# A change to a kernel

A Trainium2 kernel in Tile for eight cores. Each change is traced through the code before it is run; then its result is given, and at the end why.

## The inputs

From the reference program:

~~~python
kernel_name = 'mk_rec_standalone_d1_rec_r8_6adf0b'
_drawn_inputs = setup_float32
def setup_float32(seed: int=0):
    np.random.seed(seed)
    _w = jnp.asarray
    def _rec_inputs():
        import jax
        import jax.numpy as jnp
        _rk = jax.random.key(0)
        r_x = -0.000611745 + 1.00059 * jax.random.normal(jax.random.fold_in(_rk, 1), (512, 39, 64), jnp.float32)
        return r_x
    r_x = _rec_inputs()
    def _L0_rec_setup():
        import jax, jax.numpy as jnp
        import numpy as np
        B, M, D = (1024, 39, 64)
        H1, H2 = (128, 128)
        def _cin_forward(x, Ws):
            x0 = x
            h = x
            outs = []
            for W in Ws:
                h = jnp.einsum('bid,bjd,ijh->bhd', x0, h, W)
                outs.append(h)
            out = jnp.concatenate(outs, axis=1)
            return out.sum(axis=-1)
        key = jax.random.key(0)
        kx, k0, k1 = jax.random.split(key, 3)
        x = jax.random.normal(kx, (B, M, D), dtype=jnp.float32)
        W0 = jax.random.uniform(k0, (M, M, H1), minval=-0.05, maxval=0.05, dtype=jnp.float32)
        W1 = jax.random.uniform(k1, (M, H1, H2), minval=-0.05, maxval=0.05, dtype=jnp.float32)
        return {'x': x, 'W0': W0, 'W1': W1}
    _L0_rec_all = _L0_rec_setup()
    _L0_rec_in = {k: v for k, v in _L0_rec_all.items() if k in ('W0', 'W1')}
    del _L0_rec_all
    return {'r_x': r_x, 'L0_rec_W0': _L0_rec_in['W0'], 'L0_rec_W1': _L0_rec_in['W1']}
def setup_float32(seed=0):
    import zlib
    import numpy as np
    out = dict(_drawn_inputs(seed))
    spreads = {}
    factors = {}
    for name, (base, spread) in spreads.items():
        noise = np.random.default_rng([zlib.crc32(name.encode()), seed]).standard_normal(out[name].shape)
        drawn = base * np.exp(spread * noise) if base else spread * noise
        out[name] = jnp.asarray(drawn.astype(out[name].dtype))
    for name, factor in factors.items():
        out[name] = (out[name] * factor).astype(out[name].dtype)
    return out
def setup_inputs():
    return {k: jnp.asarray(v).astype(jnp.bfloat16) for k, v in setup_float32(0).items()}
~~~

## The kernel

This version passes the check below.

~~~python
import concourse.bass as bass
import concourse.tile as tile
from concourse import mybir
BF = mybir.dt.bfloat16
F32 = mybir.dt.float32
NB, M, D, H = 64, 39, 64, 128
XW = 60
NQ = 800
GT = 4
NG = 8
NS = 20
def input_shard_spec():
    return {"r_x": (("core_a", "core_b", "hbm"), None, None)}
def mkap(base, off, dims):
    return bass.AP(base.tensor, base.offset + off, [list(base.ap[0])] + [list(d) for d in dims])
ORDER = """
d:512 d:512 d:512 d:448 xm0:pe xe0:act d:512 d:320 xm1:pe p0.0:dve xe1:act p0.1:dve p0.2:dve p1.0:dve d:512 d:512 d:512 d:128
T0.0:pe p1.1:dve wa0:pe p0.3:dve te0.0:act p1.2:dve d:256 d:256 wa2:pe p0.4:dve we0:act wa1:pe p1.3:dve we2:act T0.1:pe p1.4:dve
xm2:pe we1:dve te0.1:act T0.2:pe xe2:dve d:256 d:256 wt0:pe te0.2:act p2.0:dve wt1:pe wv0:act T1.0:pe p2.1:dve wv1:act T1.1:pe
T1.2:pe te1.0:act p2.2:dve d:256 xm3:pe G0.0:pe te1.2:act p2.3:dve te1.1:act p2.4:dve T2.0:pe xe3:act ge0:dve te2.0:act T2.1:pe
p4.0:dve G1.0:pe te2.1:act p4.1:dve T2.2:pe p4.2:dve ge1:act T3.0:pe te2.2:act T3.1:pe xm4:pe te3.0:act p4.3:dve T3.2:pe G2.0:pe
xe4:dve te3.1:act p4.4:dve te3.2:act T4.0:pe ge2:dve T5.0:pe te4.0:act p6.0:dve T4.1:pe G3.0:pe te5.0:dve te4.1:act T4.2:pe
ge3:dve T5.1:pe te4.2:act p6.1:dve T5.2:pe te5.1:act W0:pe p6.2:dve te5.2:act G4.0:pe Wv0:act p6.3:dve p6.4:dve S0:pe ge4:act
T6.0:pe so0:act T7.0:pe te6.0.1:act te6.0.0:dve T6.1:pe G5.0:pe te7.0.1:act te7.0.0:dve te6.1.0:act te6.1.1:act T7.1:pe ge5:dve
T6.2:pe T7.2:pe te7.1.1:dve te7.1.0:act G6.0:pe te6.2:act te7.2:dve G7.0:pe G6.1:pe G7.1:pe G6.2:pe G7.2:pe ge6:dve ge7:act W1:pe
Wv1:act S1:pe so1:act
"""
def emit_all(tc, tasks, dummy):
    with tc.manual_schedule(engines={mybir.EngineType.PE, mybir.EngineType.DVE, mybir.EngineType.Activation}):
        for tok in ORDER.split():
            name, eng = tok.split(":")
            if name == "d":
                dummy(int(eng))
            else:
                tasks[name].emit(eng)
def kernel(tc, ins, outs):
    nc = tc.nc
    x, w0, w1 = ins["r_x"], ins["L0_rec_W0"], ins["L0_rec_W1"]
    out = outs[0]
    ALU = mybir.AluOpType
    COPY = mybir.ActivationFunctionType.Copy
    with (
        tc.sbuf_pool(name="const", bufs=1) as cp,
        tc.sbuf_pool(name="pp", bufs=3) as pp,
        tc.sbuf_pool(name="tp", bufs=4) as tp,
        tc.psum_pool(name="pst", bufs=3) as pst,
        tc.psum_pool(name="psg", bufs=1) as psg,
        tc.psum_pool(name="pss", bufs=1) as pss,
    ):
        xi = cp.tile([M, NB, D], BF, name="xi")
        wab = cp.tile([2 * M, M, H], BF, name="wab")
        w1s = cp.tile([H, M, H], BF, name="w1s")
        def xdma(eng, lo, hi):
            eng.dma_start(out=xi[:, lo:hi, :], in_=x[lo:hi, :, :].rearrange("b i d -> i b d"))
        xdma(nc.sync, 0, 8)
        xdma(nc.scalar, 8, 16)
        nc.sync.dma_start(out=wab[0:M, :, :], in_=w0[:, :, :])
        nc.sync.dma_start(out=wab[M:2 * M, 0:16, :], in_=w0[0:16, :, :].rearrange("a b h -> b a h"))
        nc.sync.dma_start(out=wab[M:2 * M, 16:39, :], in_=w0[16:39, :, :].rearrange("a b h -> b a h"))
        xdma(nc.sync, 16, 32)
        xdma(nc.sync, 32, 64)
        nc.sync.dma_start(out=w1s[:, :, :], in_=w1[:, :, :].rearrange("i j h -> j i h"))
        sel = cp.tile([2 * M, 58], BF, name="sel")
        nc.gpsimd.memset(sel[:], 0.0)
        for k in range(3):
            nc.gpsimd.affine_select(out=sel[:], in_=sel[:], pattern=[[1, 58]], compare_op=ALU.not_equal, fill=1.0, base=M * k - 19, channel_multiplier=-1)
        ident = cp.tile([128, 128], BF, name="ident")
        nc.gpsimd.memset(ident[:], 1.0)
        nc.gpsimd.affine_select(out=ident[:], in_=ident[:], pattern=[[1, 128]], compare_op=ALU.is_equal, fill=0.0, base=0, channel_multiplier=-1)
        stk = cp.tile([128, 32], BF, name="stk")
        nc.gpsimd.tensor_copy(stk[0:32, :], ident[0:32, 0:32])
        for k in range(1, 4):
            nc.gpsimd.tensor_copy(stk[32 * k:32 * k + 32, :], ident[32 * k:32 * k + 32, 32 * k:32 * k + 32])
        dm = cp.tile([128, 512], BF, name="dm")
        nc.vector.memset(dm[:].bitcast(mybir.dt.uint32), 0)
        xl = cp.tile([128, 32, XW], BF, name="xl")
        nc.vector.memset(xl[:, :, 58:60], 1.0)
        wq = cp.tile([128, NQ], BF, name="wq")
        nc.gpsimd.memset(wq[:, 640:800], 0.0)
        CS = [0, 128, 256, 384, 512, 640, 672]
        ws = cp.tile([128, 7, H], BF, name="ws")
        nc.gpsimd.memset(ws[:, 6, :], 0.0)
        gsb = cp.tile([128, 40, NB], BF, name="gsb")
        def evac(eng, dst, src):
            if eng == "act":
                nc.scalar.activation(dst, src, COPY)
            else:
                nc.vector.tensor_copy(dst, src)
        def evc(n):
            return {"act": (61 + n) / 1200.0 + 0.02, "dve": (62 + n) / 960.0 + 0.02}
        tasks = []
        class Task:
            def __init__(self, name, engs, prio, deps, emit, at=0.0, takes=None, frees=()):
                self.name, self.engs, self.prio, self.deps, self.emit = name, engs, prio, [d for d in deps if d], emit
                self.at, self.takes, self.frees, self.end, self.eng = at, takes, frees, None, None
                tasks.append(self)
        st = {}
        SEM = 0.12
        xev = {}
        for k, (t0, n, at) in enumerate(((0, 4, 11.05), (4, 4, 11.5), (8, 8, 15.3), (16, 8, 16.2), (24, 8, 16.2))):
            def mm(eng, t0=t0, n=n, k=k):
                ps = pss.tile([128, 8, 64], F32, name="ps_s")
                st["x", k] = ps
                for j in range(n):
                    t = t0 + j
                    nc.tensor.matmul(ps[:, j, 0:58], lhsT=xi[:, 2 * t:2 * t + 2, :].rearrange("p b d -> p (b d)"), rhs=sel[0:M, :], start=True, stop=True)
            def ev(eng, t0=t0, n=n, k=k):
                evac(eng, xl[:, t0:t0 + n, 0:58], st["x", k][:, 0:n, 0:58])
            g = t0 // 4
            m = Task(f"xm{k}", {"pe": 0.05 * n}, g - 3.0, [], mm, at=at, takes="pss")
            e = Task(f"xe{k}", evc(58 * n), g - 3.0, [m], ev, frees=("pss",))
            for t in range(t0, t0 + n):
                xev[t // 4] = e
        wadd = []
        wjobs = (((0, 1), "pst"), ((2, 3), "pst"), ((4,), "pss"))
        wm_b = []
        for k, (cs, pool) in enumerate(wjobs):
            def mb(eng, k=k, cs=cs, pool=pool):
                ps = st["w", k] = pst.tile([128, 2, 512], F32, name="ps_t") if pool == "pst" else pss.tile([128, 1, 512], F32, name="ps_s")
                for j, c in enumerate(cs):
                    for il in range(8 if c < 4 else 7):
                        nc.tensor.matmul(ps[:, j, 64 * il:64 * il + 58], lhsT=wab[:, 8 * c + il, :], rhs=sel[:, :], start=True, stop=True)
            def ev(eng, k=k, cs=cs):
                ps, n, c0 = st["w", k], len(cs), cs[0]
                ni = 8 if c0 < 4 else 7
                o = 19 + 8 * c0
                evac(eng, mkap(wq[:], c0 * 160 + 8, [[160, n], [8, NS - 1], [1, ni]]), mkap(ps[:, 0, :], o - 1, [[520, n], [-1, NS - 1], [65, ni]]))
                d0, s0 = mkap(wq[:], c0 * 160, [[160, n], [1, ni]]), mkap(ps[:, 0, :], o, [[520, n], [65, ni]])
                if eng == "act":
                    nc.scalar.activation(d0, s0, COPY, scale=0.5)
                else:
                    nc.vector.tensor_scalar_mul(d0, s0, 0.5)
            n = len(cs)
            m2 = Task(f"wa{k}", {"pe": 0.25 * n}, -3, [], mb, at=13.65 if k == 0 else 14.9, takes=pool)
            c1, c2 = evc(152 * n), evc(8 * n)
            wadd.append(Task(f"we{k}", {e: c1[e] + c2[e] for e in c1}, -3, [m2], ev, frees=(pool,)))
        wt, wsv = [], []
        for k, (a, b) in enumerate(((0, 4), (4, 7))):
            def wtm(eng, k=k, a=a, b=b):
                ps = st["wt", k] = pst.tile([128, 2, 512], F32, name="ps_t")[:, 0, 0:256].bitcast(BF).rearrange("p (c h) -> p c h", c=4) if k == 0 else pss.tile([128, 4, 128], BF, name="ps_s")
                for c in range(a, b):
                    nc.tensor.transpose(ps[:, c - a, :], wq[:, CS[c]:CS[c] + 128], ident[:, :])
            def wse(eng, k=k, a=a, b=b):
                ps = st["wt", k]
                if k == 0:
                    evac(eng, ws[:, 0:4, :], ps[:, 0:4, :])
                else:
                    evac(eng, ws[:, 4:6, :], ps[:, 0:2, :])
                    evac(eng, ws[96:128, 6, :], ps[96:128, 2, :])
            pool = "pst" if k == 0 else "pss"
            m = Task(f"wt{k}", {"pe": 0.1 * (b - a)}, -3, wadd, wtm, takes=pool)
            wsv.append(Task(f"wv{k}", evc(512), -3, [m], wse, frees=(pool,)))
        BATCH = {0: 1, 1: 1, 2: 2, 4: 2, 6: 2}
        pt = {}
        npend = {}
        for g0, n in BATCH.items():
            for k in range(5):
                def pr(eng, g0=g0, n=n, k=k):
                    if k == 0:
                        st["P", g0] = pp.tile([128, 8, NQ], BF, name="P")
                    xb = 19 + g0 * GT * XW + 8 * k
                    nc.vector.tensor_tensor(mkap(st["P", g0][:], 160 * k, [[NQ, n * GT], [8, NS], [1, 8]]),
                                            mkap(xl[:], xb, [[XW, n * GT], [0, NS], [1, 8]]),
                                            mkap(xl[:], xb, [[XW, n * GT], [-1, NS], [1, 8]]), ALU.mult)
                prev = pt.get((g0, k - 1))
                pt[g0, k] = Task(f"p{g0}.{k}", {"dve": (66 + n * GT * 80) / 960.0}, g0 - 2.5, [xev[g0], xev[g0 + n - 1], prev], pr,
                                 takes="pp" if k == 0 else None)
        gev = {}
        for g in range(NG):
            g0 = max(k for k in BATCH if k <= g)
            te = []
            tms = []
            for part, (a, b) in enumerate(((0, 3), (3, 6), (6, 7))):
                pool = "pst"
                def tm(eng, g=g, g0=g0, a=a, b=b, part=part):
                    if part == 0:
                        st["T", g] = tp.tile([128, 7, 2, GT, 40], BF, name="T")
                    P = st["P", g0]
                    ps = pst.tile([128, 2, 512], F32, name="ps_t")
                    st["t", g, part] = ps
                    for t in range(GT):
                        for c in range(a, b):
                            for h in range(2):
                                o = (c - a) * 160 + t * 40
                                nc.tensor.matmul(ps[:, h, o:o + 40], lhsT=P[64 * h:64 * h + 64, (g - g0) * GT + t, CS[c]:CS[c] + 128],
                                                 rhs=xl[64 * h:64 * h + 64, g * GT + t, 19:59], start=True, stop=True)
                def tv(eng, g=g, a=a, b=b, part=part):
                    n = b - a
                    evac(eng, st["T", g][:, a:b, :, :, :].rearrange("p c h t i -> p h c (t i)"),
                         st["t", g, part][:, :, 0:160 * n].rearrange("p h (c f) -> p h c f", c=n))
                m = Task(f"T{g}.{part}", {"pe": 0.30 if part < 2 else 0.1}, g + part * 0.01, [pt[g0, 2 if part == 0 else 4], tms[-1] if tms else None], tm, at=13.65,
                         takes=pool, frees=(("pp",) if part == 2 and (g == NG - 1 or g + 1 in BATCH) else ()))
                tms.append(m)
                if g >= 6 and part < 2:
                    def tvh(eng, h, g=g, a=a, b=b, part=part):
                        n = b - a
                        evac(eng, st["T", g][:, a:b, h, :, :].rearrange("p c t i -> p c (t i)"),
                             st["t", g, part][:, h, 0:160 * n].rearrange("p (c f) -> p c f", c=n))
                    te.append([Task(f"te{g}.{part}.{h}", evc(160 * (b - a)), g + part * 0.01, [m], lambda eng, h=h, f=tvh: f(eng, h), frees=((pool, 0.5),)) for h in range(2)])
                else:
                    te.append([Task(f"te{g}.{part}", evc(320 * (b - a)), g + part * 0.01, [m], tv, frees=((pool, 1),))])
            def gm(eng, g=g, part=0):
                T = st["T", g]
                if part == 0:
                    st["G", g] = (psg.tile([128, 512], F32, name="ps_g") if g % 2 == 0 else pss.tile([128, 512], F32, name="ps_s"))[:, 0:320].rearrange("p (h t i) -> p h t i", h=2, t=GT)
                ps = st["G", g]
                for c in ((0, 1, 2), (3, 4, 5), (6,))[part]:
                    nc.tensor.matmul(ps[:, :, :, :].rearrange("p h t i -> p (h t i)"), lhsT=ws[:, c, :],
                                     rhs=T[:, c, :, :, :].rearrange("p h t i -> p (h t i)"), start=c == 0, stop=c == 6)
            def gv(eng, g=g):
                evac(eng, mkap(gsb[:], 8 * g, [[1, 2], [2, GT], [NB, 40]]), st["G", g][:, :, :, :])
            m = None
            gb = "psg" if g % 2 == 0 else "pss"
            if g < 6:
                m = Task(f"G{g}.0", {"pe": 1.155}, g + 1.2, te[0] + te[1] + te[2] + wsv, lambda eng, f=gm: [f(eng, part=p) for p in range(3)], takes=gb)
            else:
                for part in range(3):
                    m = Task(f"G{g}.{part}", {"pe": 0.165 if part == 2 else 0.495}, g + 1.2, te[part] + wsv + [m], lambda eng, p=part, f=gm: f(eng, part=p), takes=gb if part == 0 else None)
            gev[g] = Task(f"ge{g}", evc(320), g, [m], gv, frees=((gb, 1),))
        mine = [cp.tile([32, 256], BF, name=f"mine{k}") for k in range(2)]
        for hf in range(2):
            def om(eng, hf=hf):
                ps = st["o", hf] = pst.tile([128, 2, 512], F32, name="ps_t")
                for i in range(M):
                    q = i % 4
                    nc.tensor.matmul(ps[32 * q:32 * q + 32, 0, 0:128], lhsT=gsb[:, i, 32 * hf:32 * hf + 32], rhs=w1s[:, i, :],
                                     start=i < 4, stop=i >= M - 4, tile_position=(0, 32 * q))
            def ov(eng, hf=hf):
                st["op", hf] = cp.tile([128, 128], BF, name=f"op{hf}")
                evac(eng, st["op", hf][:, :], st["o", hf][:, 0, 0:128])
            def os(eng, hf=hf):
                ps = st["o", hf]
                nc.tensor.matmul(ps[0:32, 1, 0:128], lhsT=gsb[:, 39, 32 * hf:32 * hf + 32], rhs=ident[:, :], start=True, stop=True, tile_position=(0, 0))
                nc.tensor.matmul(ps[0:32, 1, 128:256], lhsT=stk[:, :], rhs=st["op", hf][:, :], start=True, stop=True, tile_position=(0, 0))
            def oe(eng, hf=hf):
                evac(eng, mine[hf][:, :], st["o", hf][0:32, 1, 0:256])
            pr = 6.5 if hf == 0 else -5
            m = Task(f"W{hf}", {"pe": 0.75}, pr, [gev[g] for g in range(4 * hf, 4 * hf + 4)], om, at=23.5, takes="pst")
            v = Task(f"Wv{hf}", evc(128), pr, [m], ov)
            m2 = Task(f"S{hf}", {"pe": 0.2}, pr, [v], os)
            Task(f"so{hf}", evc(256), pr, [m2], oe, frees=("pst",))
        def dummy(n):
            nc.tensor.matmul(scr[:, 0:n], lhsT=dm[:, 0:128], rhs=dm[:, 0:n], start=True, stop=True)
        scr = psg.tile([128, 512], F32, name="ps_g")
        emit_all(tc, {t.name: t for t in tasks}, dummy)
        every = cp.tile([32, 2, 8, 256], BF, name="every")
        for hf in range(2):
            with tc.collective(replica_groups=[list(range(8))], shared_outs=[every[:, hf, :, :]], sems=1) as cc:
                (recv,) = cc.sems
                cc.remote_dma_broadcast_einops(every[:, hf, :, :], mine[hf][:], remote_sem=recv, repeat="R p f -> S p R f")
                cc.wait_inc(recv, 16, acquire=[every[:, hf, :, :]])
            nc.sync.dma_start(out=out[:, :].rearrange("(r h p) f -> h p r f", r=8, h=2)[hf], in_=every[:, hf, :, :])
~~~

## The check

Each version is built for the chip and then run in the instruction-level simulator with its race detector on. The run must end, and the outputs must be finite and agree with the reference within bounds. A version can fail by a data race, a semaphore race, a deadlock, NaN or inf, wrong values, a read of memory that it has not written, or a refusal by the build. The simulator fills memory that was never written with NaN and refuses most reads of bytes that still belong to an earlier tile. Tile gives a tile its slot at its first write; tiles of one tag take their slots in the order in which the code first writes them, while other ready work may be reordered; a deadlock over slots is found when the kernel is built.

## Change 1, to the kernel above

~~~diff
--- before.py
+++ after.py
@@ -14,16 +14,16 @@
 def mkap(base, off, dims):
     return bass.AP(base.tensor, base.offset + off, [list(base.ap[0])] + [list(d) for d in dims])
 ORDER = """
-d:512 d:512 d:512 d:448 xm0:pe xe0:act d:512 d:320 xm1:pe p0.0:dve xe1:act p0.1:dve p0.2:dve p1.0:dve d:512 d:512 d:512 d:128
-T0.0:pe p1.1:dve wa0:pe p0.3:dve te0.0:act p1.2:dve d:256 d:256 wa2:pe p0.4:dve we0:act wa1:pe p1.3:dve we2:act T0.1:pe p1.4:dve
-xm2:pe we1:dve te0.1:act T0.2:pe xe2:dve d:256 d:256 wt0:pe te0.2:act p2.0:dve wt1:pe wv0:act T1.0:pe p2.1:dve wv1:act T1.1:pe
-T1.2:pe te1.0:act p2.2:dve d:256 xm3:pe G0.0:pe te1.2:act p2.3:dve te1.1:act p2.4:dve T2.0:pe xe3:act ge0:dve te2.0:act T2.1:pe
-p4.0:dve G1.0:pe te2.1:act p4.1:dve T2.2:pe p4.2:dve ge1:act T3.0:pe te2.2:act T3.1:pe xm4:pe te3.0:act p4.3:dve T3.2:pe G2.0:pe
-xe4:dve te3.1:act p4.4:dve te3.2:act T4.0:pe ge2:dve T5.0:pe te4.0:act p6.0:dve T4.1:pe G3.0:pe te5.0:dve te4.1:act T4.2:pe
-ge3:dve T5.1:pe te4.2:act p6.1:dve T5.2:pe te5.1:act W0:pe p6.2:dve te5.2:act G4.0:pe Wv0:act p6.3:dve p6.4:dve S0:pe ge4:act
-T6.0:pe so0:act T7.0:pe te6.0.1:act te6.0.0:dve T6.1:pe G5.0:pe te7.0.1:act te7.0.0:dve te6.1.0:act te6.1.1:act T7.1:pe ge5:dve
-T6.2:pe T7.2:pe te7.1.1:dve te7.1.0:act G6.0:pe te6.2:act te7.2:dve G7.0:pe G6.1:pe G7.1:pe G6.2:pe G7.2:pe ge6:dve ge7:act W1:pe
-Wv1:act S1:pe so1:act
+d:512 d:512 d:512 d:448 xm0:pe xe0:dve p0.0:dve d:512 d:384 xm1:pe p0.1:dve xe1:act p0.2:dve p0.3:dve p1.0:dve d:512 d:512 d:512
+d:96 T0.0:pe wa0:pe p0.4:dve te0.0:act p1.1:dve d:192 T0.1:pe p1.2:dve we0:act wa2:pe p1.3:dve wa1:pe te0.1:act we2:dve T1.0:pe
+p1.4:dve xm2:pe we1:act te1.0:dve T1.1:pe xe2:act wt0:pe te1.1:act wt1:pe p2.0:dve T1.2:pe p2.1:dve wv1:act p2.2:dve wv0:act d:256
+d:256 d:256 d:256 d:256 d:160 T0.2:pe p2.3:dve xm3:pe te0.2:act p3.0:dve d:160 T2.0:pe xe3:act p2.4:dve G0.0:pe te1.2:act p3.1:dve
+te2.0:act p3.2:dve p3.3:dve T2.1:pe ge0:act p4.0:dve T3.0:pe te2.1:act T2.2:pe G1.0:pe p3.4:dve p4.1:dve te2.2:act te3.0:act
+T3.1:pe p4.2:dve G2.0:pe ge1:act p4.3:dve te3.1:act p4.4:dve T3.2:pe ge2:act xm4:pe te3.2:dve T4.0:pe xe4:act T4.1:pe te4.0:dve
+T4.2:pe G3.0:pe te4.1:act p6.0:dve te4.2:act T5.0:pe p6.1:dve ge3:act T5.1:pe te5.0:act G4.0:pe p6.2:dve te5.1:act p6.3:dve
+T5.2:pe T6.0:pe ge4:act te5.2:dve W0:pe te6.0.0:act p6.4:dve te6.0.1:act T7.0:pe Wv0:dve T6.1:pe te7.0.1:dve S0:pe te6.1.1:act
+G5.0:pe te6.1.0:dve so0:act te7.0.0:act T7.1:pe ge5:act T6.2:pe T7.2:pe G6.0:pe te7.1.1:act te6.2:dve te7.2:act G7.0:pe
+te7.1.0:act G6.1:pe G7.1:pe G6.2:pe G7.2:pe ge6:dve ge7:act W1:pe Wv1:act S1:pe so1:act
 """
 def emit_all(tc, tasks, dummy):
     with tc.manual_schedule(engines={mybir.EngineType.PE, mybir.EngineType.DVE, mybir.EngineType.Activation}):
@@ -67,10 +67,11 @@
         ident = cp.tile([128, 128], BF, name="ident")
         nc.gpsimd.memset(ident[:], 1.0)
         nc.gpsimd.affine_select(out=ident[:], in_=ident[:], pattern=[[1, 128]], compare_op=ALU.is_equal, fill=0.0, base=0, channel_multiplier=-1)
-        stk = cp.tile([128, 32], BF, name="stk")
-        nc.gpsimd.tensor_copy(stk[0:32, :], ident[0:32, 0:32])
+        stk = cp.tile([128, 128], BF, name="stk")
+        nc.gpsimd.memset(stk[:, 32:128], 0.0)
+        nc.gpsimd.tensor_copy(stk[0:32, 0:32], ident[0:32, 0:32])
         for k in range(1, 4):
-            nc.gpsimd.tensor_copy(stk[32 * k:32 * k + 32, :], ident[32 * k:32 * k + 32, 32 * k:32 * k + 32])
+            nc.gpsimd.tensor_copy(stk[32 * k:32 * k + 32, 0:32], ident[32 * k:32 * k + 32, 32 * k:32 * k + 32])
         dm = cp.tile([128, 512], BF, name="dm")
         nc.vector.memset(dm[:].bitcast(mybir.dt.uint32), 0)
         xl = cp.tile([128, 32, XW], BF, name="xl")
@@ -80,7 +81,8 @@
         CS = [0, 128, 256, 384, 512, 640, 672]
         ws = cp.tile([128, 7, H], BF, name="ws")
         nc.gpsimd.memset(ws[:, 6, :], 0.0)
-        gsb = cp.tile([128, 40, NB], BF, name="gsb")
+        gsb = cp.tile([128, 42, NB], BF, name="gsb")
+        nc.gpsimd.memset(gsb[:, 40:42, :], 0.0)
         def evac(eng, dst, src):
             if eng == "act":
                 nc.scalar.activation(dst, src, COPY)
@@ -119,7 +121,8 @@
                 ps = st["w", k] = pst.tile([128, 2, 512], F32, name="ps_t") if pool == "pst" else pss.tile([128, 1, 512], F32, name="ps_s")
                 for j, c in enumerate(cs):
                     for il in range(8 if c < 4 else 7):
-                        nc.tensor.matmul(ps[:, j, 64 * il:64 * il + 58], lhsT=wab[:, 8 * c + il, :], rhs=sel[:, :], start=True, stop=True)
+                        i = 8 * c + il
+                        nc.tensor.matmul(ps[:, j, 64 * il + i:64 * il + i + 20], lhsT=wab[:, i, :], rhs=sel[:, i:i + 20], start=True, stop=True)
             def ev(eng, k=k, cs=cs):
                 ps, n, c0 = st["w", k], len(cs), cs[0]
                 ni = 8 if c0 < 4 else 7
@@ -131,7 +134,7 @@
                 else:
                     nc.vector.tensor_scalar_mul(d0, s0, 0.5)
             n = len(cs)
-            m2 = Task(f"wa{k}", {"pe": 0.25 * n}, -3, [], mb, at=13.65 if k == 0 else 14.9, takes=pool)
+            m2 = Task(f"wa{k}", {"pe": 0.21 * n}, -3, [], mb, at=13.65 if k == 0 else 14.9, takes=pool)
             c1, c2 = evc(152 * n), evc(8 * n)
             wadd.append(Task(f"we{k}", {e: c1[e] + c2[e] for e in c1}, -3, [m2], ev, frees=(pool,)))
         wt, wsv = [], []
@@ -150,7 +153,7 @@
             pool = "pst" if k == 0 else "pss"
             m = Task(f"wt{k}", {"pe": 0.1 * (b - a)}, -3, wadd, wtm, takes=pool)
             wsv.append(Task(f"wv{k}", evc(512), -3, [m], wse, frees=(pool,)))
-        BATCH = {0: 1, 1: 1, 2: 2, 4: 2, 6: 2}
+        BATCH = {0: 1, 1: 1, 2: 1, 3: 1, 4: 2, 6: 2}
         pt = {}
         npend = {}
         for g0, n in BATCH.items():
@@ -229,9 +232,9 @@
                 st["op", hf] = cp.tile([128, 128], BF, name=f"op{hf}")
                 evac(eng, st["op", hf][:, :], st["o", hf][:, 0, 0:128])
             def os(eng, hf=hf):
-                ps = st["o", hf]
-                nc.tensor.matmul(ps[0:32, 1, 0:128], lhsT=gsb[:, 39, 32 * hf:32 * hf + 32], rhs=ident[:, :], start=True, stop=True, tile_position=(0, 0))
-                nc.tensor.matmul(ps[0:32, 1, 128:256], lhsT=stk[:, :], rhs=st["op", hf][:, :], start=True, stop=True, tile_position=(0, 0))
+                ps, w = st["o", hf], 32 if hf else 128
+                nc.tensor.matmul(ps[0:w, 1, 0:128], lhsT=mkap(gsb[:], 39 * NB + 32 * hf, [[1, w]]), rhs=ident[:, :], start=True, stop=True, tile_position=(0, 0))
+                nc.tensor.matmul(ps[0:w, 1, 128:256], lhsT=stk[:, 0:w], rhs=st["op", hf][:, :], start=True, stop=True, tile_position=(0, 0))
             def oe(eng, hf=hf):
                 evac(eng, mine[hf][:, :], st["o", hf][0:32, 1, 0:256])
             pr = 6.5 if hf == 0 else -5
~~~

### Trace

1. Diff in order:
   - ORDER is rewritten for PE, DVE and Activation, so the sequence over tags ps_t (3), ps_s (1), ps_g (1), P (3) and T (4) changes.
   - `stk` grows from [128,32] to [128,128], with a memset of columns 32:128.
   - `gsb` grows from 40 to 42 rows, with a memset of rows 40:42.
   - `mb` writes 20 columns per i instead of 58.
   - The wa cost estimate changes (a number only).
   - BATCH splits {2: 2} into {2: 1, 3: 1}.
   - `os` uses w=128 for hf=0 and w=32 for hf=1; the stationary operand becomes `mkap(gsb[:], 39 * NB + 32 * hf, [[1, w]])`.

2. ORDER, task set. The p tokens now needed are p0, p1, p2, p3, p4 and p6, each with .0 to .4. All thirty occur. Both halves of te6.0, te6.1, te7.0 and te7.1 occur, and each xm/xe, wa/we and wt/wv pair is present.

3. ORDER, tag ps_t, 3 slots. First writes run T0.0, wa0, T0.1, wa1, T1.0, T1.1, wt0, T1.2, T0.2, T2.0, T2.1, T3.0, T2.2, T3.1, T3.2, T4.0 and so on.
   - First trips: wa1 needs te0.0, T1.0 needs we0, T1.1 needs te0.1, wt0 needs we1. All stand earlier.
   - Middle: T0.2 needs te1.1, T2.0 needs wv0, T2.1 needs te0.2, T3.0 needs te1.2, T2.2 needs te2.0, T3.1 needs te2.1, T3.2 needs te2.2, T4.0 needs te3.0. All are earlier.
   - End: W0 needs te5.1, T7.0 needs te5.2, T6.1 needs te6.0.0 and te6.0.1, T7.1, T6.2 and T7.2 between them need so0 (W0's slot), both te7.0 halves and both te6.1 halves, and W1 needs the slot freed first among those of te6.2, te7.2 and both te7.1 halves. All are earlier, so this tag has no slot cycle.

4. ORDER, the single-slot PSUM tags.
   - ps_s: xm0/xe0, xm1/xe1, wa2/we2, xm2/xe2, wt1/wv1, xm3/xe3, G1/ge1, xm4/xe4, G3/ge3, G5/ge5, G7/ge7. Each release token precedes the next writer.
   - ps_g: the last dummy is the `d:160` before T2.0, and G0.0 comes after it. Then ge0 precedes G2, ge2 precedes G4, and ge4 precedes G6.

5. BATCH and the P tag, 3 slots. P for 3 takes the slot of P for 1, whose last reader T1.2 stands before p3.0. P for 4 needs T0.2, and P for 6 needs T2.2; both are earlier. The T tag has 4 slots: te4.0 needs G0, te5.0 G1, te6.0 G2, te7.0 G3; all are earlier. With g=3, `g0 = max(k for k in BATCH if k <= g)` gives 3, so the index (g - g0) * GT + t is 0 to 3, which p3.* wrote.

6. Are producers still ahead of consumers?
   - T0.0 reads columns 0:384; p0.0 to p0.2 wrote 0:480 before it.
   - T0.1 follows p0.4, T1.1 follows p1.4, T2.1 follows p2.4, T3.1 follows p3.4 and T6.1 follows p6.4.
   - p2 and p3 need xe2, p4 needs xe3, p6 needs xe4; each is earlier.
   - G0 follows wv0, wv1 and te0.2. wt0 follows all three we tasks.

7. `mb` windows. Do they cover what `ev` reads? For chunk c and il the write covers bank columns 64·il + i to 64·il + i + 19, with i = 8c + il.
   - The first read starts at o - 1 = 18 + 8·c0 with steps 520, -1 and 65: bank column 64·il + i + 18 - s for s = 0..18, that is offsets i..i+18.
   - The second reads offset i+19. Together that is exactly the 20 written.
   - c=0, il=0 covers 0:20. c=3, il=7 covers 479:499, inside 512. c=4, il=6 covers 422:442.
   - `sel[:, i:i + 20]` ends at 58 for i=38. Columns agree with the old product, so values are unchanged.

8. `stk`. Columns 32:128 come from the memset and 0:32 from four copies over the four partition blocks. Every element is written, and `stk[:, 0:w]` yields zeros on output rows 32..127.

9. `os`, hf=0, bounds. The offset is 39·64 = 2496 and 128 elements end at 2623; the row holds 42·64 = 2688. A [128,128] stationary at position (0,0) is legal. The output `ps[0:128, 1, 0:128]` lies in bank 1 of the W0 tile. The second matmul's start clears only written bits, and nothing accumulates there.

10. `os`, hf=0, who wrote those bytes? Elements 2496..2559 are row 39, columns 0..63, and elements 2560..2623 are row 40.
    - Row 40 is covered by `nc.gpsimd.memset(gsb[:, 40:42, :], 0.0)`.
    - Row 39 has one kind of writer: `mkap(gsb[:], 8 * g, [[1, 2], [2, GT], [NB, 40]])`, which writes columns 8g..8g+7 of rows 0..39.
    - g=0 gives 0..7, g=3 gives 24..31, g=4 gives 32..39, g=5 gives 40..47, g=7 gives 56..63.
    - The old read stopped at column 31, all from ge0..ge3. The new one goes through column 63.

11. Where does S0 stand? ORDER has `ge4:act te5.2:dve W0:pe ... Wv0:dve T6.1:pe te7.0.1:dve S0:pe te6.1.1:act` and then `G5.0:pe`. ge4 is ahead, so columns 32..39 are written. G5.0 follows S0 on PE, and ge5, ge6 and ge7 are later still.
    - Could scheduling move ge5 ahead of S0? ge5 depends on G5.0, which follows S0 in the manual PE order. Tile also sees the read traced before the write and would order the write after it.
    - Row 39, columns 40..63 (elements 2536..2559) are therefore unwritten on every schedule at S0. `gsb` has no full memset and lives in the bufs=1 pool, so nothing filled it before.

12. Does the result matter? If the read went through, the 24 NaN columns would give NaN on PSUM partitions 40..63 of bank 1, columns 0:128. `oe` reads only `st["o", hf][0:32, 1, 0:256]`, so `mine[0]` itself would be finite and right. The fault is the operand read, not the final output.

13. hf=1: w=32 and offset 2528 read row 39, columns 32..63, after ge4..ge7. That is the old read and is complete.

14. Forecast: slots, windows and batches hold. The build should find no cycle. What is met first is S0's stationary operand reading 24 never-written columns of `gsb`, certain on every schedule. It should be refused as an unwritten read; the same event could be reported as a NaN on the way. A pass remains possible only if the simulator looks solely at final outputs.

Verdict before the run: it reads memory that it has not written, or goes out of bounds (chance of passing: 14 in 100).

### Result

The version read memory that it had not written, or went out of bounds.

~~~text
concourse.bass_interp.WorkerFailure: Worker process crashed during simulation: 1 (exit code 1), 2 (exit code 1), 3 (exit code 1), 4 (exit code 1), 5 (exit code 1), 6 (exit code 1), 7 (exit code 1), 8 (exit code 1)
Worker 1 raised RuntimeError: Attempt to read data for sbuf tensor gsb_151 (id: 16) accessed memory that's partially uninitialized
(The other workers' errors are in this exception's `raised`, and on stderr.)
~~~

## Trying a fix

Steps 10 and 11 found it: the message's `gsb_151` is `gsb`, and the partially uninitialized read is S0's 128-wide operand, row 39, columns 40..63. A repair must write those columns before S0 while keeping w=128; the existing memset can start one row lower.

~~~diff
--- before.py
+++ after.py
@@ -83,5 +83,5 @@
         nc.gpsimd.memset(ws[:, 6, :], 0.0)
         gsb = cp.tile([128, 42, NB], BF, name="gsb")
-        nc.gpsimd.memset(gsb[:, 40:42, :], 0.0)
+        nc.gpsimd.memset(gsb[:, 39:42, :], 0.0)
         def evac(eng, dst, src):
             if eng == "act":
~~~

Elements 2496..2559 now have zeros under them and ge0 to ge4 overwrite columns 0..39, so every element of S0's operand is written. The memset now overlaps row 39 of each ge write; it is traced first, so Tile makes ge0 and later writes wait for it. ge5 to ge7 also stay after S0's read. No space or slot count changes. What remains is a fault that the crash hid, such as a slot or value error later in the new ORDER. Chance of passing: 91 in 100.

The patched version passed the check.

The run confirms that giving row 39 a first write ends the refusal and lets the wide S0 pass; it does not show how a chip behaves, since the patched version was not run on one. The patch cures the unwritten read and keeps w=128. It also adds an ordering: every ge write, from ge0 on, now comes after the Pool memset. A memset of `gsb[:, 39, 40:64]` alone would order only ge5 to ge7.

## Why change 1 failed

The deciding rule, that a matmul's read of never-written bytes is refused even when nothing uses the product, fits the stated check, which lists a read of memory that it has not written. The message names the tile, not the instruction, but S0 is the only read of `gsb` that ORDER places before the writes of some of its columns. Before the change the hf=0 operand was 32 columns wide, so ge0 to ge3, on which W0 already depends, had filled all of it.

On a chip (not run) the output would likely be unharmed: stationary columns 40 to 63 feed only PSUM partitions 40 to 63, since the product is `lhsT.T @ rhs`, and `oe` copies partitions 0 to 31. Only the checker objects.

The trace in hindsight. The forecast before the run was right. Steps 10 and 11 decided it, with ge4 already ahead of S0 and G5.0 behind it on PE. Steps 3 to 5 hold as well: the patched version builds with the same ORDER, and no slot cycle shows. Steps 7 and 8 are borne out by its correct values. Step 14 left open a NaN report or a pass; the result settles both: the read itself was refused.

To carry over. When a matmul's stationary operand is widened, list the writer of each added column and check that it stands before the matmul in the schedule, even if the extra output partitions are never read.
